# A change to a kernel

A Trainium2 kernel in Tile for eight cores. Each change is traced through the code before it is run; then its result is given, and at the end why.

## The inputs

From the reference program:

~~~python
kernel_name = 'mk_cond_seq_d1_seqx_r4_0dc797'
~~~

The reference program's inputs, by name, type and shape, before any split over the cores:

~~~text
x: bfloat16 [32, 64, 288]
cond_1152: bfloat16 [32, 288]
L0_cond_w_adaln: bfloat16 [288, 1728]
L0_cond_b_adaln: bfloat16 [1728]
L0_cond_w_qkv: bfloat16 [288, 864]
L0_cond_b_qkv: bfloat16 [864]
L0_cond_w_proj: bfloat16 [288, 288]
L0_cond_b_proj: bfloat16 [288]
L0_cond_w_gate: bfloat16 [288, 4]
L0_cond_w1: bfloat16 [4, 288, 1152]
L0_cond_b1: bfloat16 [4, 1152]
L0_cond_w2: bfloat16 [4, 1152, 288]
L0_cond_b2: bfloat16 [4, 288]
~~~

## The kernel

This version passes the check below. Lines that stand in the diff are not repeated here, as marked.

~~~python
import concourse.bass as bass
import concourse.tile as tile
from concourse import mybir
from concourse.kernels.custom_comms.operand import get_peer_info
from concourse.libnrt import ArmIdentity
from concourse.masks import make_identity
F32 = mybir.dt.float32
BF16 = mybir.dt.bfloat16
ALU = mybir.AluOpType
ACTF = mybir.ActivationFunctionType
AX = mybir.AxisListType
ENG = mybir.EngineType
C = 288
KC = 96
NH = 16
HD = 18
NE = 4
H = 1152
NCH = H // 128
EPS = 1e-6
def input_shard_spec():
    return {
        "x": (("core_a", "core_b", "hbm"), None, None),
        "cond_1152": (("core_a", "core_b", "hbm"), None),
    }
def free_ap(ap, dims):
    return bass.AP(ap.tensor, ap.offset, [list(ap.ap[0])] + [list(d) for d in dims])
def rows(k):
    return KC + 1 if k == 2 else KC
def kernel(tc: tile.TileContext, ins: dict, outs: list) -> None:
    nc = tc.nc
    x_d, cond_d = ins["x"], ins["cond_1152"]
    wa_d, ba_d = ins["L0_cond_w_adaln"], ins["L0_cond_b_adaln"]
    wq_d, bq_d = ins["L0_cond_w_qkv"], ins["L0_cond_b_qkv"]
    wp_d, bp_d = ins["L0_cond_w_proj"], ins["L0_cond_b_proj"]
    wg_d = ins["L0_cond_w_gate"]
    w1_d, b1_d = ins["L0_cond_w1"], ins["L0_cond_b1"]
    w2_d, b2_d = ins["L0_cond_w2"], ins["L0_cond_b2"]
    out = outs[0]
    groups = [list(range(8))]
    TT = range(2)
    def split(ap):
        return ap.rearrange("(k p) n -> p k n", p=KC)
    with (
# ... lines 45 to 52 stand in the diff
        x_sb = cp.tile([128, 2, C], BF16, name="x_sb")
        nc.sync.dma_start(
            out=x_sb[:],
            in_=x_d.rearrange("b n c -> (b n) c").rearrange("(t p) c -> p t c", p=128),
        )
        wa = cp.tile([KC + 1, 3, 6 * C], BF16, name="wa")
        wq = cp.tile([KC + 1, 3, 3 * C], BF16, name="wq")
        wp = cp.tile([KC + 1, 3, C], BF16, name="wp")
        wg = cp.tile([128, 3, NE], BF16, name="wg")
        b2 = cp.tile([128, C], BF16, name="b2")
        b1r = cp.tile([NE * NCH, 128], BF16, name="b1r")
        w1 = [cp.tile([128, 2, H], BF16, name=f"w1_{e}") for e in range(NE)]
        w1r = cp.tile([128, NE, 2, 128], BF16, name="w1r")
        w1s = cp.tile([128, 128], BF16, name="w1s")
        w2 = [cp.tile([128, NCH, C], BF16, name=f"w2_{e}") for e in range(NE)]
        nc.sync.dma_start(out=wa[0:KC, :, 0 : 2 * C], in_=split(wa_d[:, 0 : 2 * C]))
        nc.scalar.dma_start(out=wq[0:KC], in_=split(wq_d[:, :]))
        nc.sync.dma_start(out=wa[KC : KC + 1, 2, :], in_=ba_d[:].unsqueeze(0))
        nc.sync.dma_start(out=wq[KC : KC + 1, 2, :], in_=bq_d[:].unsqueeze(0))
        nc.sync.dma_start(out=wa[0:KC, :, 2 * C : 6 * C], in_=split(wa_d[:, 2 * C : 6 * C]))
        nc.sync.dma_start(out=wp[0:KC], in_=split(wp_d[:, :]))
        nc.sync.dma_start(out=wp[KC : KC + 1, 2, :], in_=bp_d[:].unsqueeze(0))
        warm = cp.tile([128, 128], BF16, name="warm")
        nc.vector.memset(warm[:], 0.0)
        ident = cp.tile([128, 128], BF16, name="ident")
        make_identity(nc, ident[:])
        nhalf = cp.tile([128, 1], F32, name="nhalf")
        nc.gpsimd.memset(nhalf[:], -0.5)
        hT = cp.tile([KC + 1, 3, 256], BF16, name="hT")
        oT = cp.tile([KC + 1, 3, 256], BF16, name="oT")
        nT = cp.tile([128, 3, 256], BF16, name="nT")
        sT = cp.tile([KC + 1, 3, 4], BF16, name="sT")
        for z in (sT, hT, oT):
            nc.vector.memset(z[KC : KC + 1, 2, :], 1.0)
        vaug = cp.tile([128, 4, NH, HD + 1], BF16, name="vaug")
        nc.gpsimd.memset(vaug[:, :, :, HD : HD + 1], 1.0)
        nc.vector.memset(wg[:], 0.0)
        nc.vector.memset(b2[:], 0.0)
        cwp = [cp.tile([128, 128], BF16, name=f"cwp{t}") for t in TT]
        l8 = [cp.tile([128, 8], F32, name=f"l8_{t}") for t in TT]
        for t in TT:
            nc.vector.memset(cwp[t][:], 0.0)
            nc.vector.memset(l8[t][:], -3e38)
        for e in range(NE):
            nc.sync.dma_start(out=w1[e][:], in_=w1_d[e, 0:256, :].rearrange("(k p) n -> p k n", p=128))
            if e == 0:
                for i in range(4):
                    for jj in range(2):
                        c0 = jj * 512 + i * 128
                        nc.sync.dma_start(
                            out=w1r[32 * i : 32 * i + 32, :, jj, :],
                            in_=w1_d[:, 256:288, c0 : c0 + 128].rearrange("e r c -> r e c"),
                        )
                for f in range(NE):
                    nc.sync.dma_start(out=w1s[32 * f : 32 * f + 32, :], in_=w1_d[f, 256:288, 1024:1152])
                nc.sync.dma_start(out=wg[:, 0:2, :], in_=wg_d[0:256, :].rearrange("(k p) n -> p k n", p=128))
                nc.sync.dma_start(out=wg[0:32, 2, :], in_=wg_d[256:288, :])
                nc.sync.dma_start(out=b1r[:], in_=b1_d.rearrange("e (j c) -> (e j) c", c=128))
                nc.sync.dma_start(out=b2[0:NE, :], in_=b2_d[:, :])
# ... lines 112 to 128 stand in the diff
                for cc in range(3):
                    for k in range(3):
                        nc.tensor.matmul(
                            ps[:, q, cc, :],
                            lhsT=wcol(q, cc, k),
                            rhs=sT[0 : rows(k), k, :],
                            start=(k == 0),
                            stop=(k == 2),
                        )
            sh = cp.tile([P, 3, 4], F32, name=name + "_sh")
            sc = cp.tile([P, 3, 4], F32, name=name + "_sc")
# ... lines 140 to 176 stand in the diff
                m[:],
                ps[:].rearrange("p k (b n) -> p k b n", b=2),
                sc[:, :, sl_].unsqueeze(3).broadcast_to([kc, 3, 2, 64]),
                op=ALU.mult,
            )
            nc.vector.tensor_tensor(
                dst[0:kc, :, t * 128 : (t + 1) * 128].rearrange("p k (b n) -> p k b n", b=2),
                m[:],
                sh[:, :, sl_].unsqueeze(3).broadcast_to([kc, 3, 2, 64]),
                op=ALU.add,
            )
        x1 = [cp.tile([128, C], F32, name=f"x1_{t}") for t in TT]
# ... lines 189 to 407 stand in the diff
                (octet(0), 0, 128),
                (octet(0), 128, 256),
                (octet(1), 0, 256),
                (octet(2), 0, 256),
                (octet(3), 0, 256),
                ([(e, 8, e, 0) for e in range(NE)], 0, 256),
            ]
            def hidden(group):
                units, c0, c1 = group
                n = c1 - c0
                slots = max(u[3] for u in units) + 1
                banks = [psS.tile([128, slots, n], F32, name=f"hps{i}", tag=f"s{i}") for i in range(4)]
                for e, j, i, s_ in units:
                    lhsT = w1s[32 * i : 32 * i + 32, :] if j == 8 else w1r[32 * i : 32 * i + 32, e, s_, :]
                    nc.tensor.matmul(
                        banks[i][:, s_, :], lhsT=lhsT, rhs=nT[32 * i : 32 * i + 32, 2, c0:c1],
                        start=(s_ == 0), stop=False, skip_group_check=True, tile_position=(32 * i, 0),
                    )
                hs = [hp.tile([128, slots, n], BF16, name=f"hs{i}", tag=f"hs{i}") for i in range(4)]
                hw = [hp.tile([128, slots, n], BF16, name=f"hw{i}", tag=f"hw{i}") for i in range(4)]
                got = {}
                for e, j, i, s_ in sorted(units, key=lambda u: (u[2], u[3])):
                    for k in range(2):
                        nc.tensor.matmul(
                            banks[i][:, s_, :], lhsT=w1[e][:, k, j * 128 : (j + 1) * 128], rhs=nT[:, k, c0:c1],
                            start=False, stop=(k == 1), skip_group_check=True,
                        )
                    g = e * NCH + j
                    nc.scalar.activation(
                        hs[i][:, s_, :], banks[i][:, s_, :], ACTF.Gelu_apprx_tanh, bias=b1c[:, g : g + 1]
                    )
                    if s_ == slots - 1:
                        nc.vector.tensor_tensor(
                            hw[i][:], hs[i][:], cwb[:, e : e + 1, c0:c1].broadcast_to([128, slots, n]), op=ALU.mult
                        )
                    got[e, j] = hw[i][:, s_, :]
                return got
            acc = []
            left = [NE * NCH, NE * NCH]
            def expert_out(t, group, got):
                units, c0, c1 = group
                if not (c0 <= 128 * t < c1):
                    return
                o0 = 128 * t - c0
                for e, j, i, s_ in sorted(units, key=lambda u: (u[2], u[3])):
                    left[t] -= 1
                    nc.tensor.matmul(
                        acc[t][:], lhsT=got[e, j][:, o0 : o0 + 128], rhs=w2[e][:, j, :],
                        start=False, stop=(left[t] == 0),
                    )
            def finish(t):
                tmp = wk.tile([128, C], F32, name="tmp", tag="tmp")
                nc.vector.tensor_tensor(tmp[:], acc[t][:], gm[t][:, 1], op=ALU.mult)
                nc.vector.tensor_tensor(res[t][:], tmp[:], x1[t][:], op=ALU.add)
            arms = {int(a.logical): a for a in (ArmIdentity(k, n=128) for k in range(128))}
            out_v = out.rearrange("b n c -> (b n) c").rearrange("(r t p) c -> p r t c", r=8, t=2)
            def send(t):
                for arm in tc.SwitchCoreId([ENG.Pool], n=128):
                    rank = arm.logical % 8
                    root = arms[arm.logical - rank]
                    if rank != 0:
                        peer = get_peer_info(arm.pa, root.pa)
                        cc.remote_dma(
                            every[t][:, rank, :],
                            res[t][:],
                            remote_sem=cc.sems[t],
                            pid=peer.peer_pid,
                            routing_id=peer.peer_routing_id,
                            dma_engine_mask=peer.peer_dma_mask,
                        )
                    else:
                        total = 0
                        for r in range(1, 8):
                            src = arms[arm.logical + r]
                            total += bin(get_peer_info(src.pa, arm.pa).peer_dma_mask).count("1")
                        if t == 0:
                            cc.wait_entry_barrier(synchronizes=[every[0][:], every[1][:]])
                        cc.wait_inc(cc.sems[t], total, acquire=[every[t][:]])
                nc.sync.dma_start(out=out_v[:, 1:8, t, :], in_=every[t][:, 1:8, :])
                nc.scalar.dma_start(out=out_v[:, 0, t, :], in_=res[t][:])
            def open_acc(t):
# ... lines 489 to 495 stand in the diff
            got.append(hidden(plan[2]))
            expert_out(1, plan[1], got[1])
            for n in range(3, 6):
                got.append(hidden(plan[n]))
                if n < 5:
                    for t in TT:
                        expert_out(t, plan[n - 1], got[n - 1])
            for t in TT:
                for n in (4, 5):
                    expert_out(t, plan[n], got[n])
                finish(t)
                send(t)
~~~

## The check

Each version is built for the chip and then run in the instruction-level simulator with its race detector on. The run must end, and the outputs must be finite and agree with the reference within bounds. A version can fail by a data race, a semaphore race, a deadlock, NaN or inf, wrong values, a read of memory that it has not written, or a refusal by the build. The simulator fills memory that was never written with NaN and refuses most reads of bytes that still belong to an earlier tile. Tile gives a tile its slot at its first write; tiles of one tag take their slots in the order in which the code first writes them, while other ready work may be reordered; a deadlock over slots is found when the kernel is built. The race detector takes semaphore waits and drains, with what follows from them, as order. Queue order serves between TensorE's matmuls and transposes, except in the row-tile case below; on another engine it does not order a compute instruction's write after an earlier compute instruction's read, whatever the distance. It also counts as data races, when nothing orders them, two engines on one PSUM bank and 32-partition quadrant, reads included; two matmuls from different row tiles of one tiling mode into one bank and quadrant; and two Pool instructions in which different Q7 cores both read or both write the same 16 partitions, the cores being counted from each operand's start partition. A wait on an engine's compute instruction covers its earlier compute instructions. Most reads of SBUF or PSUM bytes last written under another tensor's name are refused, padding included.

## Change 1, to the kernel above

~~~diff
--- before.py
+++ after.py
@@ -45,8 +45,9 @@
         tc.sbuf_pool(name="const", bufs=1) as cp,
         tc.sbuf_pool(name="work", bufs=2) as wk,
         tc.sbuf_pool(name="hid", bufs=2) as hp,
-        tc.psum_pool(name="psA", bufs=4) as psA,
+        tc.psum_pool(name="psA", bufs=3) as psA,
         tc.psum_pool(name="psS", bufs=1) as psS,
+        tc.psum_pool(name="psW", bufs=1) as psW,
     ):
         cond = cp.tile([4, C], BF16, name="cond")
         nc.scalar.dma_start(out=cond[:], in_=cond_d[:, :])
@@ -112,17 +113,10 @@
             nc.sync.dma_start(out=w2[e][:], in_=w2_d[e].rearrange("(k p) n -> p k n", p=128))
         every = [cp.tile([128, 8, C], BF16, name=f"every{t}") for t in TT]
         res = [cp.tile([128, C], BF16, name=f"res{t}") for t in TT]
-        wps = psS.tile([128, 128], F32, name="wps", tag="s3")
-        for _ in range(90):
-            nc.tensor.matmul(wps[:], lhsT=warm[:], rhs=warm[:], start=True, stop=True)
-        th = wk.tile([4, C], F32, name="th")
-        nc.scalar.activation(th[:], cond[:], ACTF.Tanh, scale=0.5)
-        sl = wk.tile([4, C], BF16, name="sl")
-        nc.vector.scalar_tensor_tensor(sl[:], th[:], 1.0, cond[:], op0=ALU.add, op1=ALU.mult)
-        sps = psA.tile([KC, 3, 4], BF16, name="sps", tag="big")
-        for k in range(3):
-            nc.tensor.transpose(sps[:, k, :], sl[:, k * KC : (k + 1) * KC], ident[0:4, 0:4])
-        nc.vector.tensor_scalar(sT[0:KC], sps[:], 0.5, None, op0=ALU.mult)
+        wps = psW.tile([128, 128], F32, name="wps")
+        def keep_warm(n):
+            for _ in range(n):
+                nc.tensor.matmul(wps[:], lhsT=warm[:], rhs=warm[:], start=True, stop=True)
         def mod_cols(name, P, wcol):
             ps = psA.tile([P, 2, 3, 4], F32, name=name, tag="big")
             for q in range(2):
@@ -140,37 +134,33 @@
             nc.vector.tensor_scalar(sc[:], ps[:, 1], 1.0, None, op0=ALU.add)
             nc.vector.tensor_copy(sh[:], ps[:, 0])
             return sh, sc
-        def layernorm(src, tag, wide):
+        def layernorm_stats(src, tag):
             st = wk.tile([128, 6], F32, name="st_" + tag, tag="st_" + tag)
             nc.vector.bn_stats(st[:], src)
             mv = wk.tile([128, 2], F32, name="mv_" + tag, tag="mv_" + tag)
             nc.vector.bn_aggr(mv[:], st[:])
-            rs = wk.tile([128, 1], F32, name="rs_" + tag, tag="rs_" + tag)
             ve = wk.tile([128, 1], F32, name="ve_" + tag, tag="ve_" + tag)
             nc.vector.tensor_scalar(ve[:], mv[:, 1:2], EPS, None, op0=ALU.add)
+            rs = wk.tile([128, 1], F32, name="rs_" + tag, tag="rs_" + tag)
             nc.gpsimd.tensor_tensor(rs[:], ve[:], nhalf[:], op=ALU.pow)
-            n = 384 if wide else C
-            xh = wk.tile([128, n], BF16, name="xh_" + tag, tag="xh_" + tag)
+            return mv, rs
+        def layernorm_apply(src, stats, tag, wide):
+            mv, rs = stats
+            xh = wk.tile([128, 384 if wide else C], BF16, name="xh_" + tag, tag="xh_" + tag)
+            nc.vector.tensor_scalar(xh[:, 0:C], src, mv[:, 0:1], rs[:], op0=ALU.subtract, op1=ALU.mult)
             if wide:
-                nc.vector.tensor_scalar(
-                    xh[:, 0:256], src[:, 0:256], mv[:, 0:1], rs[:], op0=ALU.subtract, op1=ALU.mult
-                )
-                nc.gpsimd.tensor_scalar(
-                    xh[:, 256:384].rearrange("p (r c) -> p r c", r=4),
-                    src[:, 256:288].unsqueeze(1).broadcast_to([128, 4, 32]),
-                    mv[:, 0:1], rs[:], op0=ALU.subtract, op1=ALU.mult,
-                )
-            else:
-                nc.vector.tensor_scalar(xh[:], src, mv[:, 0:1], rs[:], op0=ALU.subtract, op1=ALU.mult)
+                nc.vector.tensor_copy(
+                    xh[:, C:384].rearrange("p (r c) -> p r c", r=3),
+                    xh[:, 256:C].unsqueeze(1).broadcast_to([128, 3, 32]),
+                )
             return xh
         def transposed(src, kc=KC):
             ps = psA.tile([kc, 3, 128], BF16, name="tp", tag="big")
             for k in range(3):
                 nc.tensor.transpose(ps[:, k, :], src[:, k * kc : (k + 1) * kc], ident[:])
             return ps
-        def modulate(xh, t, dst, sh, sc):
+        def modulate(ps, t, dst, sh, sc):
             kc = sh.shape[0]
-            ps = transposed(xh, kc)
             sl_ = slice(2 * t, 2 * t + 2)
             m = wk.tile([kc, 3, 2, 64], F32, name="m", tag="m")
             nc.vector.tensor_tensor(
@@ -189,219 +179,275 @@
         gm = [cp.tile([128, 2, C], F32, name=f"gm{t}") for t in TT]
         cols = [slice(t * 128, (t + 1) * 128) for t in TT]
         wqp = cp.tile([KC + 1, 3, 2 * NH * 32], BF16, name="wqp")
-        for k in range(3):
-            src = free_ap(wq[0 : rows(k), k, 0:1], [[HD, 2 * NH], [1, 32]])
-            dst = wqp[0 : rows(k), k].rearrange("p (h d) -> p h d", d=32)
-            if k == 0:
-                nc.scalar.copy(dst, src)
+        def repack(k, copy):
+            copy(
+                wqp[0 : rows(k), k].rearrange("p (h d) -> p h d", d=32),
+                free_ap(wq[0 : rows(k), k, 0:1], [[HD, 2 * NH], [1, 32]]),
+            )
+        srep = cp.tile([KC + 1, 3, 4, 64], BF16, name="srep")
+        wam = cp.tile([KC + 1, 3, 2, 4, 32], BF16, name="wam")
+        b1c = cp.tile([128, NE * NCH], F32, name="b1c")
+        qk = {}
+        vps, sps_, P, negm, pps, PT, ops_, oS, n2 = {}, {}, {}, {}, {}, {}, {}, {}, {}
+        def project_qk(t, part):
+            ps = psA.tile([128, 4, 128], F32, name="qk", tag="big")
+            for g in range(4):
+                c0 = part * 512 + g * 128
+                for k in range(3):
+                    nc.tensor.matmul(
+                        ps[:, g, :],
+                        lhsT=wqp[0 : rows(k), k, c0 : c0 + 128],
+                        rhs=hT[0 : rows(k), k, cols[t]],
+                        start=(k == 0),
+                        stop=(k == 2),
+                    )
+            dst = wk.tile([128, 4, 128], BF16, name=f"qk{part}", tag=f"qk{part}")
+            if part == 0:
+                nc.scalar.copy(dst[:], ps[:])
             else:
-                (nc.gpsimd if k == 2 else nc.vector).tensor_copy(dst, src)
-        xhs = [layernorm(x_sb[:, t, :], f"a{t}", False) for t in TT]
-        srep = cp.tile([KC + 1, 3, 4, 64], BF16, name="srep")
-        nc.gpsimd.tensor_copy(srep[0:KC], sT[0:KC].unsqueeze(3).broadcast_to([KC, 3, 4, 64]))
-        nc.gpsimd.memset(srep[KC : KC + 1, 2], 1.0)
-        wam = cp.tile([KC + 1, 3, 2, 4, 32], BF16, name="wam")
-        for k in range(3):
-            nc.gpsimd.tensor_copy(
-                wam[0 : rows(k), k],
-                free_ap(wa[0 : rows(k), k, 3 * C + 256 : 3 * C + 257], [[C, 2], [0, 4], [1, 32]]),
+                nc.vector.tensor_copy(dst[:], ps[:])
+            qk[t, part] = dst
+        def scores(t):
+            if t == 0:
+                for i in range(4):
+                    sps_[i] = psS.tile([128, 2, 4, 64], F32, name=f"s{i}", tag=f"s{i}")
+                    P[i] = cp.tile([128, 2, 4, 64], BF16, name=f"P{i}")
+            negm[t] = wk.tile([128, 4, 4], BF16, name="negm", tag="negm")
+            for g in range(4):
+                for i in range(4):
+                    for bb in range(2):
+                        nc.tensor.matmul(
+                            sps_[i][64 * bb : 64 * bb + 64, t, g, :],
+                            lhsT=qk[t, 0][32 * i : 32 * i + HD, g, 64 * bb : 64 * bb + 64],
+                            rhs=qk[t, 1][32 * i : 32 * i + HD, g, 64 * bb : 64 * bb + 64],
+                            start=(t == 0 and g == 0),
+                            stop=False,
+                            skip_group_check=True,
+                            tile_position=(32 * i, 64 * bb),
+                        )
+        def row_max(t, i):
+            nc.vector.tensor_reduce(negm[t][:, i, :], sps_[i][:, t], axis=AX.X, op=ALU.max, negate=True)
+        def softmax(t, i):
+            nc.tensor.matmul(
+                sps_[i][:, t],
+                lhsT=ident[:],
+                rhs=negm[t][:, i, :].unsqueeze(2).broadcast_to([128, 4, 64]),
+                start=False,
+                stop=True,
+                skip_group_check=True,
             )
-        for t in TT:
-            nc.gpsimd.memset(every[t][:], 0.0)
-        with tc.collective(replica_groups=groups, shared_outs=[every[0][:], every[1][:]], sems=2) as cc:
+            nc.scalar.activation(P[i][:, t], sps_[i][:, t], ACTF.Exp, scale=float(HD) ** -0.5)
+        def values(b):
+            ps = psA.tile([128, NH, HD], F32, name="vps", tag="big")
+            for k in range(3):
+                for dup in range(2):
+                    nc.tensor.matmul(
+                        ps[64 * dup : 64 * dup + 64].rearrange("p h d -> p (h d)"),
+                        lhsT=hT[0 : rows(k), k, b * 64 : b * 64 + 64],
+                        rhs=wq[0 : rows(k), k, 2 * C : 3 * C],
+                        start=(k == 0),
+                        stop=(k == 2),
+                        tile_position=(0, 64 * dup),
+                    )
+            nc.scalar.copy(vaug[:, b, :, 0:HD], ps[:])
+        def wcol2(q, cc, k):
+            if cc < 2:
+                c0 = (3 + q) * C + cc * 128
+                return wa[0 : rows(k), k, c0 : c0 + 128]
+            return wam[0 : rows(k), k, q].rearrange("p r c -> p (r c)")
+        def gate_mod(t, q, copy):
+            j = (2, 5)[q]
+            ps = psA.tile([128, C], F32, name="gps", tag="big")
+            for k in range(3):
+                nc.tensor.matmul(
+                    ps[:],
+                    lhsT=srep[0 : rows(k), k, 2 * t : 2 * t + 2].rearrange("p b n -> p (b n)"),
+                    rhs=wa[0 : rows(k), k, j * C : (j + 1) * C],
+                    start=(k == 0),
+                    stop=(k == 2),
+                )
+            copy(gm[t][:, q], ps[:])
+        def flip(t, i):
+            if i == 0:
+                pps[t] = psA.tile([128, 8, 128], BF16, name="pps", tag="big")
+                PT[t] = wk.tile([128, 8, 128], BF16, name="PT", tag="PT")
+            for gp in range(2):
+                nc.tensor.transpose(
+                    pps[t][:, 2 * i + gp, :], P[i][:, t, 2 * gp : 2 * gp + 2, :].rearrange("p g k -> p (g k)"), ident[:]
+                )
+        def flip_copy(t, half, copy):
+            copy(PT[t][:, 4 * half : 4 * half + 4], pps[t][:, 4 * half : 4 * half + 4])
+        def mix(t):
+            ops = [psA.tile([128, 8, HD + 1], F32, name=f"ops{h2}", tag="big") for h2 in range(2)]
+            ops_[t] = ops
+            for j in range(8):
+                i, gp = j // 2, j % 2
+                for h2 in range(2):
+                    for bb in range(2):
+                        nc.tensor.matmul(
+                            ops[h2][64 * bb : 64 * bb + 64, j, :],
+                            lhsT=PT[t][64 * h2 : 64 * h2 + 64, j, 64 * bb : 64 * bb + 64],
+                            rhs=vaug[64 * h2 : 64 * h2 + 64, 2 * t + bb, 8 * gp + 4 * h2 + i, :],
+                            start=True,
+                            stop=True,
+                            skip_group_check=True,
+                            tile_position=(64 * h2, 64 * bb),
+                        )
+        def normalise(t):
+            o_sb = wk.tile([128, NH, HD], BF16, name="o_sb", tag="o_sb")
+            oS[t] = o_sb
+            o_v = o_sb[:].rearrange("p (gp h2 i) d -> p h2 i gp d", gp=2, h2=2, i=4)
+            ops = ops_[t]
+            for h2 in range(2):
+                r = wk.tile([128, 8, 1], F32, name="r", tag="r")
+                nc.vector.reciprocal(r[:], ops[h2][:, :, HD : HD + 1])
+                nc.vector.tensor_tensor(
+                    o_v[:, h2],
+                    ops[h2][:, :, 0:HD].rearrange("p (i gp) d -> p i gp d", gp=2),
+                    r[:].rearrange("p (i gp) d -> p i gp d", gp=2).broadcast_to([128, 4, 2, HD]),
+                    op=ALU.mult,
+                )
+        def turn(t):
+            ps = transposed(oS[t][:].rearrange("p h d -> p (h d)"))
+            nc.scalar.copy(oT[0:KC, :, cols[t]], ps[:])
+        def project(t):
+            pj = psA.tile([128, C], F32, name="pj", tag="big")
+            for k in range(3):
+                nc.tensor.matmul(
+                    pj[:],
+                    lhsT=oT[0 : rows(k), k, cols[t]],
+                    rhs=wp[0 : rows(k), k, :],
+                    start=(k == 0),
+                    stop=(k == 2),
+                )
+            t2 = wk.tile([128, C], F32, name="t2", tag="t1")
+            nc.vector.tensor_tensor(t2[:], pj[:], gm[t][:, 0], op=ALU.mult)
+            nc.vector.tensor_tensor(x1[t][:], t2[:], x_sb[:, t, :], op=ALU.add)
+        cwT = [wk.tile([128, 128], BF16, name=f"cwT{t}", tag=f"cwT{t}") for t in TT]
+        cwb = cp.tile([128, NE, 256], BF16, name="cwb")
+        def logits(t):
+            lg = psA.tile([128, NE], F32, name="lg", tag="big")
+            for k in range(3):
+                nc.tensor.matmul(lg[:], lhsT=nT[:, k, cols[t]], rhs=wg[:, k, :], start=(k == 0), stop=(k == 2))
+            nc.vector.tensor_copy(l8[t][:, 0:NE], lg[:])
+        def gates(t):
+            l = l8[t]
+            m8 = wk.tile([128, 8], F32, name="m8", tag="m8")
+            nc.vector.max(m8[:], l[:])
+            nm = wk.tile([128, 1], F32, name="nm", tag="nm")
+            nc.vector.tensor_scalar(nm[:], m8[:, 0:1], m8[:, 1:2], -0.5, op0=ALU.add, op1=ALU.mult)
+            tg = wk.tile([128, NE], F32, name="tg", tag="tg")
+            nc.scalar.activation(tg[:], l[:, 0:NE], ACTF.Tanh, bias=nm[:])
+            nc.vector.tensor_scalar(tg[:], tg[:], 0.5, 0.5, op0=ALU.mult, op1=ALU.add)
+            nc.vector.scalar_tensor_tensor(
+                cwp[t][:, 0:NE], l[:, 0:NE], m8[:, 1:2], tg[:], op0=ALU.is_ge, op1=ALU.mult
+            )
+        def gate_rows(t):
+            cps = psA.tile([128, 128], BF16, name="cps", tag="big")
+            nc.tensor.transpose(cps[:], cwp[t][:], ident[:])
+            nc.vector.tensor_copy(cwT[t][:], cps[:])
+            bps = psA.tile([128, NE, 128], F32, name="bps", tag="big")
+            for e in range(NE):
+                nc.tensor.matmul(
+                    bps[:, e, :], lhsT=ident[:, e : e + 1].broadcast_to([128, 128]), rhs=cwT[t][:],
+                    start=True, stop=True, skip_group_check=True,
+                )
+            nc.vector.tensor_copy(cwb[:, :, cols[t]], bps[:])
+        def bias_cols():
+            ps = psA.tile([128, NE * NCH], BF16, name="b1ps", tag="big")
+            nc.tensor.transpose(ps[:], b1r[:], ident[0 : NE * NCH, 0 : NE * NCH])
+            nc.vector.tensor_copy(b1c[:], ps[:])
+        with tc.manual_schedule(engines={ENG.PE, ENG.DVE, ENG.Activation}):
+            keep_warm(32)
+            th = wk.tile([4, C], F32, name="th")
+            nc.scalar.activation(th[:], cond[:], ACTF.Tanh, scale=0.5)
+            sl = wk.tile([4, C], BF16, name="sl")
+            st1 = [layernorm_stats(x_sb[:, 0, :], "a0")]
+            nc.vector.scalar_tensor_tensor(sl[:], th[:], 1.0, cond[:], op0=ALU.add, op1=ALU.mult)
+            slps = psA.tile([KC, 3, 4], BF16, name="slps", tag="big")
+            for k in range(3):
+                nc.tensor.transpose(slps[:, k, :], sl[:, k * KC : (k + 1) * KC], ident[0:4, 0:4])
+            st1.append(layernorm_stats(x_sb[:, 1, :], "a1"))
+            nc.vector.tensor_scalar(sT[0:KC], slps[:], 0.5, None, op0=ALU.mult)
+            keep_warm(8)
+            repack(0, nc.scalar.copy)
+            repack(2, nc.gpsimd.tensor_copy)
+            xh1 = [layernorm_apply(x_sb[:, t, :], st1[t], f"a{t}", False) for t in TT]
+            repack(1, nc.vector.tensor_copy)
+            nc.gpsimd.tensor_copy(srep[0:KC], sT[0:KC].unsqueeze(3).broadcast_to([KC, 3, 4, 64]))
+            nc.gpsimd.memset(srep[KC : KC + 1, 2], 1.0)
+            for k in range(3):
+                nc.gpsimd.tensor_copy(
+                    wam[0 : rows(k), k],
+                    free_ap(wa[0 : rows(k), k, 3 * C + 256 : 3 * C + 257], [[C, 2], [0, 4], [1, 32]]),
+                )
+            for t in TT:
+                nc.gpsimd.memset(every[t][:], 0.0)
             sh1, sc1 = mod_cols(
                 "m1", KC, lambda q, cc, k: wa[0 : rows(k), k, q * C + cc * KC : q * C + (cc + 1) * KC]
             )
+            tp = [transposed(xh1[t]) for t in TT]
             for t in TT:
-                modulate(xhs[t], t, hT, sh1, sc1)
-            qk = []
-            for t in TT:
-                pair = []
-                for part in range(2):
-                    ps = psA.tile([128, 4, 128], F32, name="qk", tag="big")
-                    for g in range(4):
-                        c0 = part * 512 + g * 128
-                        for k in range(3):
-                            nc.tensor.matmul(
-                                ps[:, g, :],
-                                lhsT=wqp[0 : rows(k), k, c0 : c0 + 128],
-                                rhs=hT[0 : rows(k), k, cols[t]],
-                                start=(k == 0),
-                                stop=(k == 2),
-                            )
-                    dst = wk.tile([128, 4, 128], BF16, name=f"qk{part}", tag=f"qk{part}")
-                    nc.scalar.copy(dst[:], ps[:])
-                    pair.append(dst)
-                qk.append(pair)
-            P, negm = [], []
-            def scores(t):
-                qT, kT = qk[t]
-                Pt = wk.tile([128, 4, 4, 64], BF16, name="P", tag="P")
-                nm = wk.tile([128, 4, 4], BF16, name="negm", tag="negm")
-                sps_ = []
-                for i in range(4):
-                    s_ps = psS.tile([128, 4, 64], F32, name=f"s{i}", tag=f"s{i}")
-                    sps_.append(s_ps)
-                for g in range(4):
-                    for i in range(4):
-                        for bb in range(2):
-                            nc.tensor.matmul(
-                                sps_[i][64 * bb : 64 * bb + 64, g, :],
-                                lhsT=qT[32 * i : 32 * i + HD, g, 64 * bb : 64 * bb + 64],
-                                rhs=kT[32 * i : 32 * i + HD, g, 64 * bb : 64 * bb + 64],
-                                start=(g == 0),
-                                stop=False,
-                                skip_group_check=True,
-                                tile_position=(32 * i, 64 * bb),
-                            )
-                for i in range(4):
-                    nc.vector.tensor_reduce(nm[:, i, :], sps_[i][:], axis=AX.X, op=ALU.max, negate=True)
-                    nc.tensor.matmul(
-                        sps_[i][:],
-                        lhsT=ident[:],
-                        rhs=nm[:, i, :].unsqueeze(2).broadcast_to([128, 4, 64]),
-                        start=False,
-                        stop=True,
-                        skip_group_check=True,
-                    )
-                    nc.scalar.activation(Pt[:, i], sps_[i][:], ACTF.Exp, scale=float(HD) ** -0.5)
-                P.append(Pt)
-            def values(t):
-                for bb in range(2):
-                    b = 2 * t + bb
-                    ps = psA.tile([128, NH, HD], F32, name="vps", tag="big")
-                    for k in range(3):
-                        for dup in range(2):
-                            nc.tensor.matmul(
-                                ps[64 * dup : 64 * dup + 64].rearrange("p h d -> p (h d)"),
-                                lhsT=hT[0 : rows(k), k, b * 64 : b * 64 + 64],
-                                rhs=wq[0 : rows(k), k, 2 * C : 3 * C],
-                                start=(k == 0),
-                                stop=(k == 2),
-                                tile_position=(0, 64 * dup),
-                            )
-                    nc.scalar.copy(vaug[:, b, :, 0:HD], ps[:])
-            for t in TT:
-                scores(t)
-                values(t)
-            def wcol2(q, cc, k):
-                if cc < 2:
-                    c0 = (3 + q) * C + cc * 128
-                    return wa[0 : rows(k), k, c0 : c0 + 128]
-                return wam[0 : rows(k), k, q].rearrange("p r c -> p (r c)")
+                modulate(tp[t], t, hT, sh1, sc1)
+            keep_warm(16)
+            project_qk(0, 0)
+            project_qk(0, 1)
+            project_qk(1, 0)
+            scores(0)
+            project_qk(1, 1)
+            for i in range(4):
+                row_max(0, i)
+            values(0)
+            softmax(0, 0)
+            values(1)
+            softmax(0, 1)
+            scores(1)
+            for i in range(2):
+                row_max(1, i)
+            flip(0, 0)
+            softmax(0, 2)
+            flip(0, 1)
+            flip_copy(0, 0, nc.vector.tensor_copy)
+            softmax(0, 3)
+            for i in range(2, 4):
+                row_max(1, i)
+            flip(0, 2)
+            gate_mod(0, 0, nc.scalar.copy)
+            softmax(1, 0)
+            flip(0, 3)
+            flip_copy(0, 1, nc.scalar.copy)
+            softmax(1, 1)
+            values(2)
+            values(3)
+            mix(0)
+            normalise(0)
+            softmax(1, 2)
+            softmax(1, 3)
+            for i in range(4):
+                flip(1, i)
+            flip_copy(1, 0, nc.vector.tensor_copy)
+            flip_copy(1, 1, nc.scalar.copy)
+            turn(0)
+            gate_mod(1, 0, nc.scalar.copy)
+            mix(1)
+            project(0)
+            normalise(1)
+            st2 = {0: layernorm_stats(x1[0][:], "b0")}
+            turn(1)
             sh2, sc2 = mod_cols("m2", 128, wcol2)
-            def gate_mods(t):
-                for q, j in enumerate((2, 5)):
-                    ps = psA.tile([128, C], F32, name="gps", tag="big")
-                    for k in range(3):
-                        nc.tensor.matmul(
-                            ps[:],
-                            lhsT=srep[0 : rows(k), k, 2 * t : 2 * t + 2].rearrange("p b n -> p (b n)"),
-                            rhs=wa[0 : rows(k), k, j * C : (j + 1) * C],
-                            start=(k == 0),
-                            stop=(k == 2),
-                        )
-                    nc.scalar.copy(gm[t][:, q], ps[:])
-            PT = []
-            def flip(t):
-                pps = psA.tile([128, 8, 128], BF16, name="pps", tag="big")
-                PTt = wk.tile([128, 8, 128], BF16, name="PT", tag="PT")
-                for j in range(8):
-                    i, gp = j // 2, j % 2
-                    nc.tensor.transpose(
-                        pps[:, j, :], P[t][:, i, 2 * gp : 2 * gp + 2, :].rearrange("p g k -> p (g k)"), ident[:]
-                    )
-                nc.vector.tensor_copy(PTt[:, 0:4], pps[:, 0:4])
-                nc.scalar.copy(PTt[:, 4:8], pps[:, 4:8])
-                PT.append(PTt)
-            def mix(t):
-                o_sb = wk.tile([128, NH, HD], BF16, name="o_sb", tag="o_sb")
-                o_v = o_sb[:].rearrange("p (gp h2 i) d -> p h2 i gp d", gp=2, h2=2, i=4)
-                ops = [psA.tile([128, 8, HD + 1], F32, name=f"ops{h2}", tag="big") for h2 in range(2)]
-                for j in range(8):
-                    i, gp = j // 2, j % 2
-                    for h2 in range(2):
-                        for bb in range(2):
-                            nc.tensor.matmul(
-                                ops[h2][64 * bb : 64 * bb + 64, j, :],
-                                lhsT=PT[t][64 * h2 : 64 * h2 + 64, j, 64 * bb : 64 * bb + 64],
-                                rhs=vaug[64 * h2 : 64 * h2 + 64, 2 * t + bb, 8 * gp + 4 * h2 + i, :],
-                                start=True,
-                                stop=True,
-                                skip_group_check=True,
-                                tile_position=(64 * h2, 64 * bb),
-                            )
-                for h2 in range(2):
-                    r = wk.tile([128, 8, 1], F32, name="r", tag="r")
-                    nc.vector.reciprocal(r[:], ops[h2][:, :, HD : HD + 1])
-                    nc.vector.tensor_tensor(
-                        o_v[:, h2],
-                        ops[h2][:, :, 0:HD].rearrange("p (i gp) d -> p i gp d", gp=2),
-                        r[:].rearrange("p (i gp) d -> p i gp d", gp=2).broadcast_to([128, 4, 2, HD]),
-                        op=ALU.mult,
-                    )
-                ps = transposed(o_sb[:].rearrange("p h d -> p (h d)"))
-                nc.scalar.copy(oT[0:KC, :, cols[t]], ps[:])
-            def project(t):
-                pj = psA.tile([128, C], F32, name="pj", tag="big")
-                for k in range(3):
-                    nc.tensor.matmul(
-                        pj[:],
-                        lhsT=oT[0 : rows(k), k, cols[t]],
-                        rhs=wp[0 : rows(k), k, :],
-                        start=(k == 0),
-                        stop=(k == 2),
-                    )
-                t2 = wk.tile([128, C], F32, name="t2", tag="t1")
-                nc.vector.tensor_tensor(t2[:], pj[:], gm[t][:, 0], op=ALU.mult)
-                nc.vector.tensor_tensor(x1[t][:], t2[:], x_sb[:, t, :], op=ALU.add)
-            cwT = [wk.tile([128, 128], BF16, name=f"cwT{t}", tag=f"cwT{t}") for t in TT]
-            cwb = cp.tile([128, NE, 256], BF16, name="cwb")
-            def gates(t):
-                lg = psA.tile([128, NE], F32, name="lg", tag="big")
-                for k in range(3):
-                    nc.tensor.matmul(
-                        lg[:], lhsT=nT[:, k, cols[t]], rhs=wg[:, k, :], start=(k == 0), stop=(k == 2)
-                    )
-                l = l8[t]
-                nc.vector.tensor_copy(l[:, 0:NE], lg[:])
-                m8 = wk.tile([128, 8], F32, name="m8", tag="m8")
-                nc.vector.max(m8[:], l[:])
-                nm = wk.tile([128, 1], F32, name="nm", tag="nm")
-                nc.vector.tensor_scalar(nm[:], m8[:, 0:1], m8[:, 1:2], -0.5, op0=ALU.add, op1=ALU.mult)
-                tg = wk.tile([128, NE], F32, name="tg", tag="tg")
-                nc.scalar.activation(tg[:], l[:, 0:NE], ACTF.Tanh, bias=nm[:])
-                nc.vector.tensor_scalar(tg[:], tg[:], 0.5, 0.5, op0=ALU.mult, op1=ALU.add)
-                nc.vector.scalar_tensor_tensor(
-                    cwp[t][:, 0:NE], l[:, 0:NE], m8[:, 1:2], tg[:], op0=ALU.is_ge, op1=ALU.mult
-                )
-                cps = psA.tile([128, 128], BF16, name="cps", tag="big")
-                nc.tensor.transpose(cps[:], cwp[t][:], ident[:])
-                nc.vector.tensor_copy(cwT[t][:], cps[:])
-                bps = psA.tile([128, NE, 128], F32, name="bps", tag="big")
-                for e in range(NE):
-                    nc.tensor.matmul(
-                        bps[:, e, :], lhsT=ident[:, e : e + 1].broadcast_to([128, 128]), rhs=cwT[t][:],
-                        start=True, stop=True, skip_group_check=True,
-                    )
-                nc.vector.tensor_copy(cwb[:, :, cols[t]], bps[:])
-            b1c = cp.tile([128, NE * NCH], F32, name="b1c")
-            def bias_cols():
-                ps = psA.tile([128, NE * NCH], BF16, name="b1ps", tag="big")
-                nc.tensor.transpose(ps[:], b1r[:], ident[0 : NE * NCH, 0 : NE * NCH])
-                nc.vector.tensor_copy(b1c[:], ps[:])
-            for t in TT:
-                flip(t)
-                gate_mods(t)
-                mix(t)
+            project(1)
+            n2[0] = layernorm_apply(x1[0][:], st2[0], "b0", True)
+            st2[1] = layernorm_stats(x1[1][:], "b1")
+            gate_mod(0, 1, nc.scalar.copy)
+            gate_mod(1, 1, nc.scalar.copy)
             bias_cols()
-            for t in TT:
-                project(t)
-            xh2 = [layernorm(x1[t][:], f"b{t}", True) for t in TT]
-            for t in TT:
-                modulate(xh2[t], t, nT, sh2, sc2)
-            for t in TT:
-                gates(t)
+            keep_warm(20)
+            tp2 = transposed(n2[0], 128)
+            modulate(tp2, 0, nT, sh2, sc2)
+            n2[1] = layernorm_apply(x1[1][:], st2[1], "b1", True)
+            tp2 = transposed(n2[1], 128)
+            keep_warm(16)
+        with tc.collective(replica_groups=groups, shared_outs=[every[0][:], every[1][:]], sems=2) as cc:
             def octet(e):
                 return [(e, j, j % 4, j // 4) for j in range(8)]
             plan = [
@@ -489,7 +535,15 @@
                 a_ = psA.tile([128, C], F32, name=f"acc{t}", tag="big")
                 nc.tensor.matmul(a_[:], lhsT=cwT[t][:], rhs=b2[:], start=True, stop=False)
                 acc.append(a_)
-            got = [hidden(plan[0]), hidden(plan[1])]
+            logits(0)
+            got = [hidden(plan[0])]
+            modulate(tp2, 1, nT, sh2, sc2)
+            gates(0)
+            logits(1)
+            gate_rows(0)
+            got.append(hidden(plan[1]))
+            gates(1)
+            gate_rows(1)
             for t in TT:
                 open_acc(t)
             expert_out(0, plan[0], got[0])
~~~

### Trace

1. Hunks in order.
 - Pools: `psA` goes from 4 to 3 buffers and a new `psW` has one.
 - Prologue: `wps` moves to `psW`, `keep_warm` is defined, and the conditioning transpose moves later as `slps`.
 - Layernorm is split into stats and apply. The wide copy (columns 288 to 384 of `xh`) becomes a `tensor_copy`, and `modulate` now takes a PSUM tile.
 - The attention becomes functions called inside `tc.manual_schedule`. The score tiles become `[128, 2, 4, 64]` in tags `s0`..`s3`, shared by both `t`, and `P` becomes four const tiles.
 - `gates` is split into `logits`, `gates` and `gate_rows`; `bias_cols` moves up.
 - In the collective, `logits`, `hidden(plan[0])`, the second `modulate`, `gates` and `gate_rows` are interleaved.

2. Banks. `psA` takes 3, `psS` takes tags `s0`..`s3`, which is 4, and `psW` takes 1, total 8. `[128, 2, 4, 64]` F32 is 512 × 4 = 2048 bytes, one bank; `pps` is 8 × 128 × 2 = 2048 bytes. The space closes. `P` is 4 × 1024 bytes against the earlier 2 × 2048.

3. Do the shared score banks lose sums? `start=(t == 0 and g == 0)` clears the whole 2 KiB bank on the written quadrants (the Trainium skill's PSUM page). For `t=0, g=0`, bank `i` is cleared on partitions 0-63 by `bb=0` and on 64-127 by `bb=1`. The groups `g=1..3` find clear bits and overwrite. `softmax(0, i)` writes only `sps_[i][:, 0]`, so it adds there and leaves the `t=1` columns clear. `scores(1)` has no start, so it overwrites columns 256..511, and `softmax(1, i)` then adds the negated maximum. The sums are right. Row tile `32 * i` always goes to bank `i`, so no two row tiles of that mode meet in a bank. PE writes of `scores(1)` against the `Exp` read of `sps_[i][:, 0]` are on one tensor and one bank, and such pairs of engines are serialized.

4. Do three `psA` slots deadlock under a fixed order? First writes run `slps`, `m1`, `tp0`, `tp1`. `tp1` needs `slps` freed by `nc.vector.tensor_scalar(sT[0:KC], slps[:], ...)`, which stands earlier on DVE. Then `qk00`, `qk01`, `qk10`, `qk11`; each is freed by a copy to `dst`. `qk11`'s DVE copy precedes `row_max(0, 0)`, which depends only on the earlier `scores(0)`.
 A middle stretch: `pps0` is live from `flip(0, 0)` to `flip_copy(0, 1, nc.scalar.copy)`. In that stretch only `gate_mod(0, 0)` takes a slot, so two are in use. `values(2)` and `values(3)` follow, and `mix(0)` takes two slots, freed by `normalise(0)`.
 Late: `mix(1)` holds two and `project(0)`'s `pj` takes the third. The `pj` reads come before `normalise(1)` on DVE and need `oT` from `turn(0)`, already copied. No cycle appears.
 At the end `tp2` for `t=1` holds one slot into the collective. `lg` takes another, and `modulate(tp2, 1, ...)` frees the first. `cps` and `bps` are first written before `open_acc`, whose two tiles stay. This closes.

5. Operands of the attention. `repack` reads 32 elements from stride 18: the last head ends at 31 × 18 + 32 = 590, below 864. `repack(2, nc.gpsimd.tensor_copy)` and the `srep` and `wam` copies are on SBUF only, so Pool touches no PSUM. `row_max` fills `negm[t][:, i, :]` before `softmax(t, i)` for every pair: `row_max(1, 2)` and `row_max(1, 3)` stand before `softmax(1, 2)`. `flip(1, i)` follows all four `Exp` calls for `t=1`. `mix(0)` needs `vaug` blocks 0 and 1, written by `values(0)` and `values(1)`; `mix(1)` needs 2 and 3, also earlier. `project(0)` reads `gm[0][:, 0]` from `gate_mod(0, 0)`.

6. The wide layernorm. `xh[:, 0:C]` is written whole, then `xh[:, C:384]` is three copies of `xh[:, 256:C]`: 3 × 32 = 96 = 384 − 288. All 384 columns are written before `transposed(n2[t], 128)`. The copy is on DVE within one tile, and Tile tracks that read after write. The stats order is right: `project(0)` writes `x1[0]` before `layernorm_stats(x1[0][:], "b0")`.

7. The collective's new order, run by hand:
 `logits(0)` reads `nT[:, :, 0:128]`, written by `modulate(tp2, 0, ...)` in the manual block.
 `got = [hidden(plan[0])]` comes next. `plan[0]` is `(octet(0), 0, 128)`: `e=0`, `j=0..7`, `i=j%4`, `s_=j//4`, `slots=2`, `n=128`. Its matmuls read `nT` columns 0..127, `w1r` and `w1[0]`; its Gelu reads `b1c`, written by `bias_cols()`. These are ready.

8. What else does `hidden` read? At `s_ == slots - 1`, first for `i=0, s_=1` (`j=4`), it issues `hw[i][:], hs[i][:], cwb[:, e : e + 1, c0:c1].broadcast_to([128, slots, n]), op=ALU.mult`. That is `cwb[:, 0, 0:128]`. Who writes it? The only printed writer is `nc.vector.tensor_copy(cwb[:, :, cols[t]], bps[:])`, in `gate_rows(t)`. `gate_rows(0)` is called after `hidden(plan[0])`, `modulate`, `gates(0)` and `logits(1)`.

9. Could the scheduler put that write first? Dependencies are taken in the order in which the code issues accesses. A read traced ahead of the only write gets no edge from it; instead the write becomes a write after that read. Reordering would therefore keep the read first. `cwb` is declared by `cp.tile([128, NE, 256], BF16, name="cwb")` with no memset anywhere printed. In the version before, `gates(t)` for both `t` ran ahead of `hidden(plan[0])`, so the bytes existed.

10. Does it recur? `hidden(plan[1])`, `(octet(0), 128, 256)`, reads `cwb[:, 0, 128:256]`, and `gate_rows(1)` comes after it. Both first groups read unwritten gate weights. From `plan[2]` on, both halves are written. `open_acc` uses `cwT`, written by then, so it is no further fault.

11. Weighing. Banks, score accumulation, slot order and the wide copy close. The read of `cwb` before `gate_rows(0)` is certain on every schedule. It is the tile's first access, so the tile may not even have a slot; whether the builder stops it or the simulator meets its NaN fill, the fault is a read of never-written memory. The forecast is a failure by reading unwritten memory.

Verdict before the run: it reads memory that it has not written, or goes out of bounds (chance of passing: 3 in 100).

### Result

The version read memory that it had not written, or went out of bounds.

~~~text
concourse.bass_interp.WorkerFailure: Worker process crashed during simulation: 1 (exit code 1), 2 (exit code 1), 3 (exit code 1), 4 (exit code 1), 5 (exit code 1), 6 (exit code 1), 7 (exit code 1), 8 (exit code 1)
Worker 1 raised RuntimeError: Attempt to read data for sbuf tensor cwb_206 (id: 50) accessed memory that's uninitialized
(The other workers' errors are in this exception's `raised`, and on stderr.)
~~~

## Trying a fix

Steps 8 to 10 found it. The message names `cwb_206`, the tile `cwb`, as uninitialized on all eight workers. The repair puts `gate_rows(0)` before `hidden(plan[0])` and `gate_rows(1)` before `hidden(plan[1])`; zeroing `cwb` would only make the products wrong.

~~~diff
--- before.py
+++ after.py
@@ -537,12 +537,12 @@
                 acc.append(a_)
             logits(0)
+            gates(0)
+            gate_rows(0)
             got = [hidden(plan[0])]
             modulate(tp2, 1, nT, sh2, sc2)
-            gates(0)
             logits(1)
-            gate_rows(0)
-            got.append(hidden(plan[1]))
             gates(1)
             gate_rows(1)
+            got.append(hidden(plan[1]))
             for t in TT:
                 open_acc(t)
~~~

Each half of `cwb` is now written before its first traced read, so the multiplies wait for it. In `psA`, `tp2` holds one slot while `lg`, `cps` and `bps` share two; the copy of `lg` frees a slot for `bps`, and `modulate` frees the third before `open_acc`. The build had already closed the manual block. The remaining risk is a race or wrong value that the early stop hid, which seems small. Chance of passing: 88 in 100.

The patched version passed the check.

The pass confirms that issuing each half of `cwb` before its read cures the fault; the patched version was not run on a chip. It gives up issuing `hidden(plan[0])` ahead of `gates(0)` and `gate_rows(0)`, and `hidden(plan[1])` ahead of `gates(1)`. Issuing only the multiply later was another place. The cause's "on all eight workers" is too wide: the message prints that error for Worker 1, and only exit codes for the others.

## Why change 1 failed

Tile takes dependencies from the order in which the code issues accesses, so a read issued ahead of its only writer gets no edge from it. Before the change, `gates(t)` wrote both halves ahead of every `hidden` call.

By the code a chip would be harmed: the first eight hidden chunks of expert 0 would be scaled by whatever bytes lay in the tile, instead of the gate weights.

The trace in hindsight. Step 8 decided it, by asking who writes `cwb`; steps 9 and 10 confirmed the order for both halves. Step 4 also holds on a recount: between `flip(0, 0)` and `flip_copy(0, 1, nc.scalar.copy)` only `gate_mod(0, 0)` takes a new slot, and `values(2)` and `values(3)` come after that stretch. The first run reached the simulation, so the three slots of `psA` formed no cycle found in building. It ended before any output was compared; the patched version leaves the score code of step 3 as it is and passed, which bears out those sums.

To carry over. When a producer such as `gates` is split and its pieces are interleaved with consumers, list every tensor that each moved call reads and check that the write of the part it reads is issued earlier, including reads buried inside helpers such as `hidden`.
